# A change to a kernel

A Trainium2 kernel in raw Bass. Each change is traced through the code before it is run; then its result is given, and at the end why.

## The kernel

This version passes the check below. Parts that the changes do not touch are left out, as marked.

~~~python
from contextlib import ExitStack
from math import exp
import concourse.bass as bass
from concourse import mybir
import numpy as np
F32 = mybir.dt.float32
BF16 = mybir.dt.bfloat16
I32 = mybir.dt.int32
U8 = mybir.dt.uint8
ALU = mybir.AluOpType
ACT = mybir.ActivationFunctionType
AX_X = mybir.AxisListType.X
P = 128
B, S, D = 8, 512, 256
TB = S // P
NT = B * TB
KD = D // P
SC = 64
NH, HD = 16, 16
HH = NH // KD
NP = HH // 2
G = 4
GR = P // G
VW = HD + 1
LN_EPS = 1e-5
STAGES = ["L0_xattn", "L0_ffn", "L1_xattn", "L1_ffn", "L2_xattn", "L2_ffn", "L3_xattn", "L3_ffn"]
NE, DE = 8, 704
KE = -(-DE // P)
HE = DE // 2
MOE_TILES = 2 * B * S // P + NE - 1
E_N = 2 * KD * DE + KE * D
MOE_N = 3400
def shape_constants():
# ... lines 34 to 37 left out
    half = np.arange(2)
    for name, scale in (("of_head8", 64 ** -0.5), ("of_head4", 0.25)):
# ... lines 40 to 65 left out
def constant_columns():
    at, cols = 0, {}
# ... lines 68 to 73 left out
CONST_AT, CONST_N = constant_columns()
W_N, A_N = 9216, 17100
# ... lines 76 to 85 left out
        self.tensor, self.at, self.end = tensor, first, end
    def take(self, *shape):
        n = 1
        for s in shape:
            n *= s
        ap = self.tensor[:, self.at:self.at + n]
        self.at += n
        assert self.at <= self.end, (self.at, self.end)
        if len(shape) == 2:
            ap = ap.rearrange("p (a b) -> p a b", b=shape[1])
        elif len(shape) == 3:
            ap = ap.rearrange("p (a b c) -> p a b c", b=shape[1], c=shape[2])
        elif len(shape) == 4:
            ap = ap.rearrange("p (a b c d) -> p a b c d", b=shape[1], c=shape[2], d=shape[3])
        return ap
class Order:
    def __init__(self, eng, sem):
        self.eng, self.sem, self.base, self.k, self.i, self.per = eng, sem, 0, 0, None, 0
    def mark(self, ins):
        ins.then_inc(self.sem, 1)
        self.k += 1
    def turn(self, i, per):
        self.base, self.i, self.per, self.k = self.base + self.k, i, per, 0
# ... lines 109 to 111 left out
    def settle(self, back=0):
        v = self.base + self.k - back
        self.eng.wait_ge(self.sem, v if self.i is None else self.i * self.per + v)
class Names:
    pass
def flamingo_kernel(nc, T, out, stages):
    ctx = ExitStack()
    with ctx:
# ... lines 120 to 130 left out
            def take(name):
                if len(taken) < len(held):
                    num = held[len(taken)].num
                    nc.release_semaphore(held[len(taken)])
                    held[len(taken)] = nc.alloc_semaphore(name=name, num=num)
                else:
                    held.append(nc.alloc_semaphore(name=name))
                taken.append(held[len(taken)].num)
                numbers[k % 2] = taken
                return held[len(taken) - 1]
            return take
        x_all = sb("x_all", [P, NT + TB, D])
        consts = sb("consts", [P, CONST_N])
        ctx2T = sb("ctx2T", [P, KD, B, 2 * SC])
        tg = sb("tg", [P, 8])
        minus_half = sb("minus_half", [P, TB])
# ... lines 147 to 149 left out
        xnT = sb("xnT", [P, KD, S])
        stats = sb("stats", [P, TB, 6])
        mean_var = sb("mean_var", [P, TB, 2])
        var_eps = sb("var_eps", [P, TB])
        rstd = sb("rstd", [P, TB])
        moe_small = sb("moe_small", [P, MOE_N])
        PS = ctx.enter_context(nc.psum_tensor("PS", [P, 8, 512], F32))
        def const(name, rows=P):
            at, n = CONST_AT[name]
            return consts[0:rows, at:at + n]
        ident = const("ident")
# ... lines 161 to 167 left out
        x_updated = sem("x_updated")
        zeros_ready = sem("zeros_ready")
        sems_cleared = sem("sems_cleared")
        spare = sem("spare")
# ... lines 172 to 176 left out
        for k, name in enumerate(stages):
# ... lines 178 to 182 left out
            half = STAGES.index(name) % 2
# ... lines 184 to 204 left out
        def dve_layernorm(dve, order, s, i, last_read=None):
            for t in range(TB):
                order.mark(dve.bn_stats(stats[:, t, :], x_all[:, i * TB + t, :]))
            order.settle()
            dve.sem_inc(spare, 1)
            for t in range(TB):
                order.mark(dve.bn_aggr(mean_var[:, t, :], stats[:, t, :]))
            order.settle()
            dve.tensor_scalar(var_eps[:], mean_var[:, :, 1], LN_EPS, None, ALU.add).then_inc(s.var_ready, 1)
            dve.wait_ge(s.rstd_ready, i + 1)
            dve.wait_ge(s.xnT_psum, KD * i)
            if last_read is not None:
                dve.wait_ge(*last_read)
            for t in range(TB):
                dve.tensor_scalar(xn[:, t, :], x_all[:, i * TB + t, :], mean_var[:, t, 0:1], rstd[:, t:t + 1],
                                  ALU.subtract, ALU.mult).then_inc(s.ln_ready, 1)
# ... lines 221 to 235 left out
        LN_MARKS = 2 * TB
# ... lines 237 to 246 left out
        def pool_rstd(pool, s, i):
            pool.wait_ge(s.var_ready, i + 1)
            nc.gpsimd.tensor_tensor(rstd[:], var_eps[:], minus_half[:], ALU.pow).then_inc(s.rstd_ready, 1)
        def pe_transpose_xn(pe, s, i, banks=(0, 1), src=None, ready=None):
            src = xn if src is None else src
            for k in range(KD):
                for t in range(TB):
                    if k == 0:
                        pe.wait_ge(ready or s.ln_ready, TB * i + t + 1)
                    last = nc.tensor.transpose(PS[:, banks[k], t * P:(t + 1) * P], src[:, t, k * P:(k + 1) * P], ident)
                last.then_inc(s.xnT_psum, 1)
        def act_copy_xnT(act, s, i, banks=(0, 1)):
            for k in range(KD):
                act.wait_ge(s.xnT_psum, KD * i + k + 1)
                nc.scalar.activation(xnT[:, k, :], PS[:, banks[k], :], ACT.Copy).then_inc(s.xnT_ready, 1)
        env = Names()
        env.LN_MARKS, env.PS, env.act_copy_xnT, env.const = LN_MARKS, PS, act_copy_xnT, const
        env.ctx2T, env.dve_layernorm, env.ident, env.mean_var = ctx2T, dve_layernorm, ident, mean_var
        env.minus_half, env.nc, env.ones_bf = minus_half, nc, ones_bf
        env.pe_transpose_xn, env.pool_rstd, env.rstd, env.spare = pe_transpose_xn, pool_rstd, rstd, spare
        env.stage_start, env.stats, env.var_eps, env.x_all = stage_start, stats, var_eps, x_all
        env.x_updated, env.xn, env.xnT, env.zeros_ready = x_updated, xn, xnT, zeros_ready
        env.x_loaded = x_loaded
        env.pool_order, env.ln_stats, env.ln_variance, env.ln_apply = pool_order, ln_stats, ln_variance, ln_apply
        def load_x(sp, b):
            sp.dma_start(x_all[:, b * TB:(b + 1) * TB, :], T["x"][b].rearrange("(t p) d -> p t d", p=P)).then_inc(x_loaded[min(b, 2)], 16)
        def clear_sems(sp, k):
            for lo, hi in runs(clears[k]):
                last = sp.sem_clear(range(lo, hi))
            last.then_inc(sems_cleared, 1)
        env.clear_sems, env.sems_cleared = clear_sems, sems_cleared
        @block.sync
        def _(sp):
            for k, s in enumerate(plans):
                if k > 0:
                    sp.wait_ge(x_updated, NT * k)
                if k >= 2 and not s.handed:
                    clear_sems(sp, k)
                if s.name == "L1_xattn":
                    clear_sems(sp, k + 1)
                if k == 0:
                    for dst, src in s.first_loads:
                        sp.dma_start(dst, src).then_inc(s.keys_loaded, 16)
                    load_x(sp, 0)
                    for dst, src in s.loads:
                        sp.dma_start(dst, src).then_inc(s.weights_loaded, 16)
                    for b in range(1, B):
                        load_x(sp, b)
                for later in plans[k + 1:k + 2]:
                    for dst, src in later.first_loads:
                        sp.dma_start(dst, src).then_inc(later.keys_loaded, 16)
                    for dst, src in later.loads:
# ... lines 299 to 304 stand in the diff
                    if later.handed and later.front:
                        for entered in (s.xnT_psum, s.xnT_ready, s.ln_ready, s.rstd_ready):
                            sp.wait_ge(entered, 1)
                        clear_sems(sp, k + 1)
        @block.gpsimd
        def _(pool):
            nc.gpsimd.memset(minus_half[:], -0.5).then_inc(pool_order, 1)
            pool.wait_ge(pool_order, 1)
            order = Order(pool, pool_order)
            order.k = 1
            for s in plans:
                stage_start(pool, s)
                s.pool(pool, order, env, s)
        @block.scalar
        def _(act):
# ... lines 320 to 323 left out
            act.dma_start(tg[:, 0:4], T["g_xattn"].rearrange("(a n) -> a n", a=1).broadcast_to([P, 4])).then_inc(gates_loaded, 16)
            act.dma_start(tg[:, 4:8], T["g_ffn"].rearrange("(a n) -> a n", a=1).broadcast_to([P, 4])).then_inc(gates_loaded, 16)
            act.wait_ge(gates_loaded, 32)
            nc.scalar.activation(tg[:], tg[:], ACT.Tanh).then_inc(gates_ready, 1)
            for k in range(KD):
                act.wait_ge(ctx_psum, k + 1)
                src = PS[:, k, :].rearrange("p (b s) -> p b s", s=SC)
                for e in range(2):
                    nc.scalar.activation(ctx2T[:, k, :, e * SC:(e + 1) * SC], src, ACT.Copy).then_inc(ctx_ready, 1)
# ... lines 333 to 363 left out
    take = s.w.take
    s.wq, s.wk, s.wv, s.wo = take(KD, D), take(KD, D), take(KD, D), take(KD, D)
    s.bq, s.bk, s.bv, s.bo = take(KD), take(KD), take(D), take(D)
    s.of_head, s.minus_max, s.sums = take(2), take(KD, P), take(GR)
# ... lines 368 to 387 left out
    s.kT = take(KD, B * SC)
    s.vbd = take(B, D)
    s.max, s.maxT = take(S), take(S)
    take = s.a.take
# ... lines 392 to 394 left out
    s.mean_var, s.var_eps, s.rstd = take(NT, 2), take(NT), take(NT)
    s.probsT = take(KD, 4, S)
# ... lines 397 to 400 left out
        s.a.at = s.previous.back_end
    if s.masked:
        s.keep = take(B * SC)
# ... lines 404 to 408 left out
    s.handed = s.previous if L != "L0" else None
# ... lines 410 to 412 left out
    s.sems = {n: sem(f"{s.name}_{n}") for n in (
        "k_psum", "k_ready", "v_psum", "v_ready", "keys", "zeroed", "setup", "q_psum", "q_ready", "swap_psum", "swap_read", "q_roped",
        "scores", "max_ready", "maxT_psum", "maxT_ready", "shifted_psum", "exp_ready", "pv_psum",
        "den_psum", "recip_ready", "o_ready", "y_psum", "biased")}
# ... lines 417 to 424 left out
def wait_for(eng, sem, value):
    if not (isinstance(value, int) and value <= 0):
        eng.wait_ge(sem, value)
def all_turns(eng, turn, order=None, marks=0):
    turn(0, 0, first=True)
    with eng.Fori(0, (B - 2) // 2) as j:
        if order is not None:
            order.turn(j, 2 * marks)
        turn(2 * j + 1, 1)
        turn(2 * j + 2, 0)
    if order is not None:
        order.end((B - 2) // 2)
    turn(B - 1, 1, ahead=False)
    turn(B, 0, ahead=False, drain=True)
BANK_O, BANK_DEN, BANK_M = 4, 5, 6
def xattn_pe(pe, e, s):
    PS, nc = e.PS, e.nc
# ... lines 442 to 446 left out
        last.then_inc(s.sems["k_psum"], 1)
# ... lines 448 to 451 left out
        pe.wait_ge(s.sems["k_ready"], KD)
# ... lines 453 to 456 left out
        wait_for(pe, s.sems["v_ready"], 2 * (p - 1))
# ... lines 458 to 461 left out
        last.then_inc(s.sems["v_psum"], 1)
# ... lines 463 to 478 left out
    def scores(b, f):
# ... lines 480 to 483 left out
        wait_for(pe, s.sems["exp_ready"], 2 * (b - 1) + f)
# ... lines 485 to 496 left out
        last.then_inc(s.sems["scores"], 1)
# ... lines 498 to 500 left out
            pe.wait_ge(s.sems["v_ready"], B)
# ... lines 502 to 517 left out
    def values(b, f):
        if b == 0 and f == 0:
            pe.wait_ge(s.sems["v_ready"], B)
        pe.wait_ge(s.sems["exp_ready"], 2 * b + f + 1)
        wait_for(pe, s.sems["o_ready"], KD * b + f)
        for c in range(G):
            at = (G * f + c) * GR
# ... lines 525 to 544 left out
    if m:
        yT = routing_yT(e)
    def turn_y(b):
        pe.wait_ge(m.sems["y_ready"], TB * (b + 1))
# ... lines 549 to 569 left out
        nc.tensor.matmul(out, e.const("before"), m.picked[:, TB * NE:(2 * TB + 1) * NE], start=True, stop=False)
# ... lines 571 to 581 left out
        now, before, old, route, place = turn_of(s, n)
# ... lines 583 to 661 left out
    u.rows = T["unit_rows"].rearrange("(b t p) d -> b p t d", p=P, t=TB)
    c = Carver(small, 0, MOE_N)
    u.sum, u.minus_mean, u.ssq, u.rstd, u.n2 = (c.take(NT) for _ in range(5))
    u.rnorm, u.scale, u.norm, u.shift, u.raw, u.dots = (c.take(NT) for _ in range(6))
    u.first = c.at
    u.unit = c.take(2, TB, D)
    u.end = c.at + S
    u.sems = {n: sem(f"{s.name}_unit_{n}") for n in ("summed", "mean", "squared", "scaled", "ready", "product", "dot", "dots")}
# ... lines 670 to 680 left out
def unit_rows(act, e, u, b):
    act.wait_ge(u.sems["scaled"], b + 1)
    for t in range(TB):
        n = b * TB + t
        e.nc.scalar.activation(u.unit[:, b % 2, t, :], e.x_all[:, n, :], ACT.Identity, bias=u.shift[:, n:n + 1],
                             scale=u.scale[:, n:n + 1]).then_inc(u.sems["ready"], 1)
# ... lines 687 to 690 left out
        e.nc.scalar.activation(tile, tile, ACT.Copy, accum_out=u.raw[:, b * TB + t:b * TB + t + 1]).then_inc(u.sems["dot"], 1)
# ... lines 692 to 700 left out
def xattn_act(act, order, e, s):
    PS, nc = e.PS, e.nc
    handed = s.handed if s.front else None
# ... lines 704 to 707 left out
        act.wait_ge(s.sems["k_psum"], f + 1)
        nc.scalar.activation(s.kT[:, f, :], PS[:, s.k_bank + f, :], ACT.Identity, bias=s.bk[:, f:f + 1]).then_inc(s.sems["k_ready"], 1)
# ... lines 710 to 713 left out
    def query(b, f):
# ... lines 715 to 718 left out
        nc.scalar.activation(s.raw[:, f, :] if s.rope else s.qT[:, b % 3, f, :], PS[:, BANK_M + f, :], ACT.Identity,
                             bias=s.bq[:, f:f + 1]).then_inc(s.sems["q_ready"], 1)
    def exponentials(b, f):
        act.wait_ge(s.sems["shifted_psum"], 2 * b + f + 1)
        bias = dict(bias=s.bias_of_key[:, s.of_turn[b]:s.of_turn[b] + 1]) if s.masked else {}
        nc.scalar.activation(s.probsT[:, f, :, :], PS[:, 0:G, :], ACT.Exp, **bias).then_inc(s.sems["exp_ready"], 1)
# ... lines 725 to 729 left out
        yT = routing_yT(e)
# ... lines 731 to 756 left out
                                 bias=m.shift[:, b % 2, t:t + 1], scale=m.scale[:, b % 2, t:t + 1]).then_inc(m.sems["y_ready"], 1)
# ... lines 758 to 761 left out
                                 scale=m.res_scale[:, b % 2, t:t + 1]).then_inc(m.sems["residual"], 1)
        act.wait_ge(m.sems["residual"], TB * (b + 1))
# ... lines 764 to 804 left out
        now, before, old, route, place = turn_of(s, n)
# ... lines 806 to 840 left out
def xattn_dve(dve, order, e, s):
    PS = e.PS
    handed = s.handed if s.front else None
    def stats(b):
# ... lines 845 to 881 left out
    dve.wait_ge(s.sems["k_ready"], KD)
# ... lines 883 to 903 left out
    def place_values(p):
        dve.wait_ge(s.sems["v_psum"], p + 1)
        dve.wait_ge(s.sems["zeroed"], 2)
        src = PS[:, BANK_O + p % 2, :].rearrange("p (b j e d) -> p b j e d", b=2, e=2, d=HD)
        dst = s.vbd[:, 2 * p:2 * p + 2, :].rearrange("p b (j e d) -> p b j e d", e=2, d=HD)
        bv = s.bv.rearrange("p (o j e d) -> p o j e d", o=1, e=2, d=HD)
# ... lines 910 to 912 left out
                .then_inc(s.sems["v_ready"], 1)
# ... lines 914 to 925 left out
        dve.wait_ge(s.sems["scores"], 2 * b + f + 1)
# ... lines 927 to 1013 left out
    def norm_scales(b):
        par = b % 2
        dve.wait_ge(m.sems["norm_rstd"], b + 1)
        wait_for(dve, m.sems["residual"], TB * (b - 1))
# ... lines 1018 to 1031 left out
    dve.tensor_scalar(s.gbo, s.bo, s.gate, None, ALU.mult).then_inc(s.sems["setup"], 1)
# ... lines 1033 to 1038 left out
        now, before, old, route, place = turn_of(s, n)
        last = route and n >= B + 2
# ... lines 1041 to 1093 left out
def xattn_pool(pool, order, e, s):
# ... lines 1095 to 1105 left out
    handed = s.handed if m else None
# ... lines 1107 to 1120 left out
    pool.wait_ge(s.sems["setup"], 1)
# ... lines 1122 to 1131 left out
        wait_for(pool, m.sems["residual"], TB * (b - 1))
        nc.gpsimd.tensor_tensor(m.rstd[:, b % 2, :, :].rearrange("p c t -> p (c t)"), m.var.rearrange("p c t -> p (c t)"),
                                m.minus_half, ALU.pow).then_inc(m.sems["norm_rstd"], 1)
    def row_ends(b):
        y, par = m.y_rows[b % Y_BUFS], b % 2
        pool.wait_ge(m.sems["share_ready"], b + 1)
        pool.wait_ge(m.sems["y_ready"], TB * (b + 1))
# ... lines 1139 to 1169 left out
        nc.gpsimd.tensor_tensor(u.shift[:, c], u.minus_mean[:, c], u.scale[:, c], ALU.mult).then_inc(u.sems["scaled"], 1)
# ... lines 1171 to 1177 left out
                    .then_inc(c.sems["setup"], 1)
# ... lines 1179 to 1211 left out
    for n in range(s.turns):
        now, before, old, route, place = turn_of(s, n)
# ... lines 1214 to 1221 left out
        if place:
            if now:
                pool.wait_ge(s.sems["scores"], 2 * n + 2)
# ... lines 1225 to 1228 left out
FF = 1024
KF = FF // P
def plan_ffn1(s, T, sem, small):
    take = s.w.take
    s.w1, s.w2 = take(KD, FF), take(KF, D)
    s.sc1, s.sc2 = take(KD, FF), take(KF, D)
    s.b1, s.gamma, s.beta, s.b2 = take(KF), take(KD), take(KD), take(D)
    n = {c: T["L1_ffn_" + c] for c in ("q1", "q2", "sc1", "sc2", "b1", "gamma", "beta", "b2")}
    s.q1, s.q2 = s.w1.bitcast(I32), s.w2.bitcast(I32)
    s.loads += [(s.q1, n["q1"].rearrange("p (k n) -> p k n", k=KD)), (s.q2, n["q2"].rearrange("p (k n) -> p k n", k=KF)),
                (s.sc1.rearrange("p k n -> p (k n)"), n["sc1"].broadcast_to([P, KD * FF])),
                (s.sc2.rearrange("p k n -> p (k n)"), n["sc2"].broadcast_to([P, KF * D])),
                (s.b1, n["b1"]), (s.gamma, n["gamma"]), (s.beta, n["beta"]), (s.b2, n["b2"].broadcast_to([P, D]))]
    take = s.a.take
    s.yT = take(KF, S)
    s.a.at = s.previous.recip_end
    s.xng, s.hT = take(TB, D), take(KD, S)
# ... lines 1246 to 1291 stand in the diff
    if w == 0:
        dve.wait_ge(s.weights_loaded, 16 * len(s.loads))
        order.mark(dve.scalar_tensor_tensor(s.w1, s.q1, 128.0, s.sc1, ALU.subtract, ALU.mult))
        order.mark(dve.tensor_scalar(s.half_gate, s.gate, 0.5, None, ALU.mult))
    else:
        order.mark(dve.scalar_tensor_tensor(s.w2, s.q2, 128.0, s.sc2, ALU.subtract, ALU.mult))
        order.settle()
        dve.tensor_scalar(s.gb2, s.b2, s.half_gate, None, ALU.mult).then_inc(s.sems["setup"], 1)
def ffn1_first_norm(dve, order, e, s, i):
    dve.wait_ge(e.x_updated, s.x_before - NT + TB * (i + 1))
    for t in range(TB):
        order.mark(dve.bn_stats(e.stats[:, t, :], e.x_all[:, (B - 1 - i) * TB + t, :]))
    order.settle()
    for t in range(TB):
        order.mark(dve.bn_aggr(e.mean_var[:, t, :], e.stats[:, t, :]))
    order.settle()
    dve.tensor_scalar(e.var_eps[:], e.mean_var[:, :, 1], LN_EPS, None, ALU.add).then_inc(s.var_ready, 1)
def ffn1_second_norm(dve, order, e, s, i):
    dve.wait_ge(s.rstd_ready, i + 1)
    wait_for(dve, s.xnT_psum, KD * i)
    wait_for(dve, s.sems["residual"], 2 * i)
    for t in range(TB):
        dve.tensor_scalar(e.xn[:, t, :], e.x_all[:, (B - 1 - i) * TB + t, :], e.mean_var[:, t, 0:1], e.rstd[:, t:t + 1],
                          ALU.subtract, ALU.mult).then_inc(s.ln_ready, 1)
    dve.wait_ge(s.ln_ready, TB * (i + 1))
    for t in range(TB):
        order.mark(dve.bn_stats(e.stats[:, t, :], e.xn[:, t, :]))
    order.settle()
    for t in range(TB):
        order.mark(dve.bn_aggr(e.mean_var[:, t, :], e.stats[:, t, :]))
    order.settle()
    dve.tensor_scalar(e.var_eps[:], e.mean_var[:, :, 1], LN_EPS, None, ALU.add).then_inc(s.sems["var2_ready"], 1)
def ffn1_rows(dve, order, e, s, i):
    dve.wait_ge(s.sems["rstd2_ready"], i + 1)
    for t in range(TB):
        dve.tensor_scalar(s.hn[:, t, :], e.xn[:, t, :], e.mean_var[:, t, 0:1], e.rstd[:, t:t + 1],
# ... lines 1328 to 1347 stand in the diff
        pool.wait_ge(s.sems["var2_ready"], i + 1)
        nc.gpsimd.tensor_tensor(e.rstd[:], e.var_eps[:], e.minus_half[:], ALU.pow).then_inc(s.sems["rstd2_ready"], 1)
    front(0)
    gate = s.gate.rearrange("p (o d) -> p o d", o=1).broadcast_to([P, TB, D])
    bias = s.gb2.rearrange("p (o d) -> p o d", o=1).broadcast_to([P, TB, D])
    for i in range(B):
        tiles = e.x_all[:, (B - 1 - i) * TB:(B - i) * TB, :]
        pool.wait_ge(s.sems["hn_ready"], TB * (i + 1))
        nc.gpsimd.tensor_tensor(s.xng, e.xn[:], gate, ALU.mult).then_inc(s.sems["residual"], 1)
        pool.wait_ge(s.sems["residual"], 2 * i + 1)
# ... lines 1358 to 1363 stand in the diff
    take = s.w.take
    s.wq, s.wk, s.wv = take(KD, D), take(KD, D), take(KD, D)
    s.bq, s.bk, s.bv = take(KD), take(KD), take(D)
    s.mask = take(TB, SC)
    n = {c: T[f"{s.name}_{c}"] for c in ("wq", "wk", "wv", "bq", "bk", "bv")}
    for c, w in (("wq", s.wq), ("wk", s.wk), ("wv", s.wv)):
# ... lines 1370 to 1524 stand in the diff
        s.loads.append((s.wx[g], T[f"L2_ffn_w{n}"].rearrange("p (k n) -> p k n", k=KD)))
        s.loads.append((s.wc[g], T[f"L2_ffn_u{n}"].rearrange("p (k n) -> p k n", k=KD)))
        s.loads.append((s.bg[:, g, :], T[f"L2_ffn_b{n}"]))
    s.loads += [(s.wo, T["L2_ffn_wo"].rearrange("p (k n) -> p k n", k=KD)),
                (s.uo, T["L2_ffn_uo"].rearrange("p (k n) -> p k n", k=KD)),
                (s.bo, T["L2_ffn_bo"].broadcast_to([P, D])), (s.c0, T["L2_ffn_in_c"])]
    take = s.a.take
    s.cT = take(KD, S)
    s.gates = take(3, KD, S)
    s.a.at = s.a.end - (NT + TB) * D
    s.own = take(NT, D)
    s.last = take(TB, D)
    s.sems = {n: sem(f"{s.name}_{n}") for n in (
        "gate_psum", "gate_ready", "c_ready", "own_psum", "own_ready", "last_psum", "last_ready", "sum_ready", "pool_sum", "tanh_ready")}
    s.looks_ahead = True
    s.pe, s.act, s.dve, s.pool = ffn2_pe, ffn2_act, ffn2_dve, ffn2_pool
def ffn2_pe(pe, e, s):
    PS, nc = e.PS, e.nc
# ... lines 1543 to 1546 left out
    with pe.Fori(0, B) as i:
        pe.wait_ge(s.xnT_ready, KD * (i + 1))
# ... lines 1549 to 1574 left out
def ffn2_act(act, order, e, s):
    PS, nc = e.PS, e.nc
# ... lines 1577 to 1579 left out
    with act.Fori(0, B) as i:
        act.wait_ge(s.sems["c_ready"], i + 1)
        for g in range(3):
            for m in range(KD):
                act.wait_ge(s.sems["gate_psum"], NG * i + KD * g + m + 1)
                nc.scalar.activation(s.gates[:, g, m, :], PS[:, 2 + KD * g + m, :], ACT.Tanh if g == 2 else ACT.Sigmoid,
                                     bias=s.bg[:, g, m:m + 1]).then_inc(s.sems["gate_ready"], 1)
# ... lines 1587 to 1598 left out
        last = e.PS[:, 2:4, :].rearrange("p b (t d) -> p (b t) d", d=D)
# ... lines 1600 to 1616 left out
    PS = e.PS
# ... lines 1618 to 1644 left out
Y_BUFS = 3
# ... lines 1646 to 1649 left out
    m.hT = c.take(2, KE, P)
# ... lines 1651 to 1653 left out
    m.stats, m.mean_var = c.take(TB, 6), c.take(TB, 2)
    m.var, m.rstd, m.minus_half, m.minus_gate = c.take(2, TB), c.take(2, 2, TB), c.take(2 * TB), c.take(1)
    m.scale = m.rstd[:, :, 1, :]
# ... lines 1657 to 1662 left out
    m.pos, m.next, m.ahead = c.take(TB * NE), c.take(NE), c.take(NE)
# ... lines 1664 to 1670 left out
    m.sems = {n: sem(f"{s.name}_{n}") for n in (
        "norm_var", "norm_rstd", "norm_ready", "y_ready", "residual", "yT_psum", "yT_ready", "lr_psum", "lr_ready",
        "xn_shift", "diff_ready", "ratio_ready", "share_ready", "picked", "ranks_psum", "ranks_ready", "slots", "meta_ready")}
# ... lines 1674 to 1684 left out
def plan_moe(s, T, sem, small):
# ... lines 1686 to 1688 left out
    first = W_N - 2 * E_N
# ... lines 1690 to 1747 left out
def moe_pe(pe, e, s):
# ... lines 1749 to 1759 left out
    def widen(j):
# ... lines 1761 to 1766 left out
        for g in range(2):
            for half in range(2):
                for k in range(KD):
                    at = (g * KD + k) * DE + half * HE
# ... lines 1771 to 1782 left out
    def narrow(j):
# ... lines 1784 to 1786 left out
        for n in range(KE):
            at = 2 * KD * DE + n * D
# ... lines 1789 to 1803 left out
def moe_act(act, order, e, s):
# ... lines 1805 to 1826 left out
    def silu(j):
        for half in range(2):
            act.wait_ge(s.sems["up_psum"], 2 * j + half + 1)
            wait_for(act, s.sems["hT_psum"], 2 * (j - 1))
            nc.scalar.activation(m.h[:, j % 2, half * HE:(half + 1) * HE], PS[:, 1 + half, 0:HE], ACT.Silu)\
                .then_inc(s.sems["silu_ready"], 1)
# ... lines 1833 to 1929 left out
CH, CD = 8, 64
# ... lines 1931 to 1996 left out
LIGHT_STEPS = B * CT
HEAVY_STEPS = 2 * LIGHT_STEPS
SCORE_STEP = LIGHT_STEPS // 2 + 2
RANK_STEP = SCORE_STEP + 1
RANKS_PER_STEP = 3
# ... lines 2002 to 2688 left out
~~~

## The check

Each version is built for the chip and then run in the instruction-level simulator with its race detector on. The run must end, and the outputs must be finite and agree with the reference within bounds. A version can fail by a data race, a semaphore race, a deadlock, NaN or inf, wrong values, a read of memory that it has not written, or a refusal by the build. The simulator fills memory that was never written with NaN and refuses most reads of bytes that still belong to an earlier tile.

## Change 1, to the kernel above

~~~diff
--- before.py
+++ after.py
@@ -299,6 +299,10 @@
                         sp.dma_start(dst, src).then_inc(later.weights_loaded, 16)
                     if later.early_sync_program:
                         later.early_sync_program(sp, env, later)
+                if s.name == "L1_ffn":
+                    for entered, at in ((s.sems["up_psum"], 1), (s.xnT_ready, 1), (s.var_ready, 2), (s.rstd_ready, 1)):
+                        sp.wait_ge(entered, at)
+                    clear_sems(sp, k + 1)
                 if s.sync_program:
                     s.sync_program(sp, env, s)
                 for later in plans[k + 1:k + 2]:
@@ -1246,46 +1250,90 @@
     s.a.at = s.previous.a.at
     s.hn, s.gb2, s.half_gate = take(TB, D), take(D), take(1)
     s.sems = {n: sem(f"{s.name}_{n}") for n in (
-        "setup", "var2_ready", "rstd2_ready", "hn_ready", "up_psum", "y_ready", "down_psum", "residual")}
+        "setup", "var2_ready", "rstd2_ready", "hn_ready", "up_psum", "y_ready", "down_psum", "residual", "added")}
     s.handed = s.previous
     s.pe, s.act, s.dve, s.pool = ffn1_pe, ffn1_act, ffn1_dve, ffn1_pool
 def ffn1_front_pe(pe, e, s, i):
     e.pe_transpose_xn(pe, s, i, src=s.hn, ready=s.sems["hn_ready"])
 def ffn1_pe(pe, e, s):
     PS, nc = e.PS, e.nc
+    x = s.next
+    def up(i, n):
+        if n >= 2:
+            pe.wait_ge(s.sems["y_ready"], KF * i + n - 1)
+        for k in range(KD):
+            last = nc.tensor.matmul(PS[:, 2 + n % 2, :], s.w1[:, k, n * P:(n + 1) * P], s.hT[:, k, :],
+                                    start=k == 0, stop=k == KD - 1)
+        last.then_inc(s.sems["up_psum"], 1)
+    def down(i, t):
+        wait_for(pe, s.sems["added"], TB * i + t - 1)
+        pe.wait_ge(s.sems["y_ready"], KF * (i + 1))
+        for n in range(KF):
+            last = nc.tensor.matmul(PS[:, 6 + t % 2, 0:D], s.yT[:, n, t * P:(t + 1) * P], s.w2[:, n, :],
+                                    start=n == 0, stop=n == KF - 1)
+        last.then_inc(s.sems["down_psum"], 1)
     for i in range(B):
         pe.wait_ge(s.xnT_ready, KD * (i + 1))
-        for n in range(KF):
-            if n >= 4:
-                pe.wait_ge(s.sems["y_ready"], KF * i + n - 3)
-            for k in range(KD):
-                last = nc.tensor.matmul(PS[:, 2 + n % 4, :], s.w1[:, k, n * P:(n + 1) * P], s.hT[:, k, :],
-                                        start=k == 0, stop=k == KD - 1)
-            last.then_inc(s.sems["up_psum"], 1)
-        for t in range(TB):
-            if t == TB - 1 and i + 1 < B:
-                ffn1_front_pe(pe, e, s, i + 1)
-            pe.wait_ge(e.x_updated, s.x_before + TB * i + max(t - 1, 0))
-            pe.wait_ge(s.sems["y_ready"], KF * (i + 1))
-            for n in range(KF):
-                last = nc.tensor.matmul(PS[:, 6 + t % 2, 0:D], s.yT[:, n, t * P:(t + 1) * P], s.w2[:, n, :],
-                                        start=n == 0, stop=n == KF - 1)
-            last.then_inc(s.sems["down_psum"], 1)
+        for n in range(4):
+            up(i, n)
+        if i > 0:
+            xattn2_turn_rows(pe, e, x, i - 1)
+        for n in range(4, 6):
+            up(i, n)
+        if i > 0:
+            xattn2_scores(pe, e, x, i - 1)
+        for n in range(6, KF):
+            up(i, n)
+        if i == 0:
+            xattn2_keys(pe, e, x)
+        down(i, 0)
+        if i == 0:
+            xattn2_queries_of_keys(pe, e, x, 0)
+            xattn2_queries_of_keys(pe, e, x, 1)
+        else:
+            xattn2_turn_probs(pe, e, x, i - 1)
+        down(i, 1)
+        if i == 0:
+            xattn2_queries_of_keys(pe, e, x, 2)
+            xattn2_values_of_keys(pe, e, x, 0)
+        else:
+            xattn2_out(pe, e, x, i - 1)
+        down(i, 2)
+        if i == 0:
+            xattn2_values_of_keys(pe, e, x, 1)
+            pe.wait_ge(x.sems["v_ready"], B // 2)
+        else:
+            pe.wait_ge(e.x_updated, s.x_before + 2 * TB * i)
+        if i + 1 < B:
+            ffn1_front_pe(pe, e, s, i + 1)
+        down(i, 3)
 def ffn1_act(act, order, e, s):
     PS, nc = e.PS, e.nc
+    x = s.next
     act.wait_ge(s.weights_loaded, 16 * len(s.loads))
     def front(i):
         for k in range(KD):
             act.wait_ge(s.xnT_psum, KD * i + k + 1)
             nc.scalar.activation(s.hT[:, k, :], PS[:, k, :], ACT.Identity, bias=s.beta[:, k:k + 1],
                                  scale=s.gamma[:, k:k + 1]).then_inc(s.xnT_ready, 1)
+    def silu(i, n):
+        act.wait_ge(s.sems["up_psum"], KF * i + n + 1)
+        if n == 0:
+            wait_for(act, s.sems["down_psum"], TB * i)
+        nc.scalar.activation(s.yT[:, n, :], PS[:, 2 + n % 2, :], ACT.Silu, bias=s.b1[:, n:n + 1]).then_inc(s.sems["y_ready"], 1)
     front(0)
     for i in range(B):
-        for n in range(KF):
-            act.wait_ge(s.sems["up_psum"], KF * i + n + 1)
-            if n == 0:
-                wait_for(act, s.sems["down_psum"], TB * i)
-            nc.scalar.activation(s.yT[:, n, :], PS[:, 2 + n % 4, :], ACT.Silu, bias=s.b1[:, n:n + 1]).then_inc(s.sems["y_ready"], 1)
+        for n in range(4):
+            silu(i, n)
+        if i > 0:
+            xattn2_copy_rows(act, e, x, i - 1)
+        for n in range(4, KF):
+            silu(i, n)
+        if i == 0:
+            xattn2_copy_keys(act, e, x)
+        else:
+            xattn2_exponentials(act, e, x, i - 1)
+            xattn2_copy_probs(act, e, x, i - 1)
         if i + 1 < B:
             front(i + 1)
 def ffn1_weights(dve, order, e, s, w):
@@ -1328,20 +1376,42 @@
                           ALU.subtract, ALU.mult).then_inc(s.sems["hn_ready"], 1)
 def ffn1_dve(dve, order, e, s):
     PS = e.PS
+    x = s.next
+    def add_down(i, t):
+        dve.wait_ge(s.sems["down_psum"], TB * i + t + 1)
+        if t == 0:
+            dve.wait_ge(s.sems["residual"], 2 * (i + 1))
+        tile = e.x_all[:, (B - 1 - i) * TB + t, :]
+        dve.scalar_tensor_tensor(tile, PS[:, 6 + t % 2, 0:D], s.half_gate, tile, ALU.mult, ALU.add)\
+            .then_inc(s.sems["added"], 1)
     for i in range(B):
+        if i > 0:
+            xattn2_norm(dve, order, e, x, i - 1)
         if i + 1 < B:
             ffn1_first_norm(dve, order, e, s, i + 1)
+        if i > 0:
+            xattn2_rows(dve, e, x, i - 1)
+        if i + 1 < B:
             ffn1_second_norm(dve, order, e, s, i + 1)
             ffn1_rows(dve, order, e, s, i + 1)
-        for t in range(TB):
-            dve.wait_ge(s.sems["down_psum"], TB * i + t + 1)
-            if t == 0:
-                dve.wait_ge(s.sems["residual"], 2 * (i + 1))
-            tile = e.x_all[:, (B - 1 - i) * TB + t, :]
-            dve.scalar_tensor_tensor(tile, PS[:, 6 + t % 2, 0:D], s.half_gate, tile, ALU.mult, ALU.add)\
-                .then_inc(e.x_updated, 1)
+        if i > 0:
+            xattn2_shift(dve, order, e, x, i - 1)
+            xattn2_sums(dve, order, e, x, i - 1)
+        else:
+            xattn2_masks(dve, order, e, x)
+        add_down(i, 0)
+        add_down(i, 1)
+        if i > 0:
+            xattn2_add(dve, e, x, i - 1)
+        else:
+            xattn2_add_bias(dve, e, x, 0)
+        add_down(i, 2)
+        if i == 0:
+            xattn2_add_bias(dve, e, x, 1)
+        add_down(i, 3)
 def ffn1_pool(pool, order, e, s):
     nc = e.nc
+    x = s.next
     pool.wait_ge(s.sems["setup"], 1)
     def front(i):
         e.pool_rstd(pool, s, i)
@@ -1358,6 +1428,8 @@
         order.mark(nc.gpsimd.tensor_tensor(s.xng, s.xng, bias, ALU.add))
         order.settle()
         nc.gpsimd.tensor_tensor(tiles, tiles, s.xng, ALU.add).then_inc(s.sems["residual"], 1)
+        if i > 0:
+            xattn2_power(pool, e, x, i - 1)
         if i + 1 < B:
             front(i + 1)
 def plan_xattn2(s, T, sem, small):
@@ -1370,155 +1442,190 @@
         s.loads.append((w, n[c].rearrange("p (k n) -> p k n", k=KD)))
     s.loads += [(s.bq, n["bq"]), (s.bk, n["bk"]), (s.bv, n["bv"].broadcast_to([P, D])),
                 (s.mask.bitcast(I32), T["mask_L2"].rearrange("(t p) s -> p t s", p=P))]
+    s.a.at = s.a.at + KF * S
     take = s.a.take
     s.keep, s.bias = take(TB, SC), take(TB, SC)
+    s.rows = take(TB, D)
+    s.mean_var, s.var_eps, s.rstd = take(TB, 2), take(TB), take(TB)
     s.kT = take(KD, B * SC)
     s.bq_wide = take(KD, P)
     s.qk = take(KD, B * SC)
     s.qk_bias = take(B * SC)
     s.v = take(B, D)
-    s.sc, s.probs = take(2, TB, SC), take(2, TB, SC)
+    s.sc, s.probs = take(TB, SC), take(TB, SC)
     s.maxes, s.sums, s.scale = take(TB), take(TB), take(TB)
     s.probsT = take(TB, P)
+    s.handed = s.previous
     s.sems = {n: sem(f"{s.name}_{n}") for n in (
-        "k_psum", "k_ready", "qk_psum", "qk_ready", "v_psum", "v_ready", "setup", "scores", "shifted_ready",
-        "exp_ready", "pT_psum", "pT_ready", "out_psum", "scaled")}
-    s.pe, s.act, s.dve, s.pool = xattn2_pe, xattn2_act, xattn2_dve, xattn2_pool
-def xattn2_pe(pe, e, s):
-    PS, nc = e.PS, e.nc
+        "k_psum", "k_ready", "qk_psum", "qk_ready", "v_psum", "v_ready", "scores", "shifted_ready",
+        "exp_ready", "pT_psum", "pT_ready", "out_psum")}
+    s.pe, s.act, s.dve, s.pool = xattn2_last_pe, xattn2_last_act, xattn2_last_dve, xattn2_last_pool
+X2_BANK_S, X2_BANK_PT = 4, 5
+def xattn2_keys(pe, e, s):
+    pe.wait_ge(e.sems_cleared, s.k - 1)
+    pe.sem_inc(e.spare, 1)
     pe.wait_ge(s.weights_loaded, 16 * len(s.loads))
     for f in range(KD):
         for k in range(KD):
-            last = nc.tensor.matmul(PS[:, f, :], s.wk[:, k, f * P:(f + 1) * P], e.ctx2T[:, k, :, 0:SC],
-                                    start=k == 0, stop=k == KD - 1)
+            last = e.nc.tensor.matmul(e.PS[:, 4 + f, :], s.wk[:, k, f * P:(f + 1) * P], e.ctx2T[:, k, :, 0:SC],
+                                      start=k == 0, stop=k == KD - 1)
         last.then_inc(s.sems["k_psum"], 1)
-    pe.wait_ge(s.sems["k_ready"], KD + 1)
-    for f in range(KD + 1):
+def xattn2_queries_of_keys(pe, e, s, f):
+    if f == 0:
+        pe.wait_ge(s.sems["k_ready"], KD + 1)
+    if f == 2:
+        pe.wait_ge(s.sems["qk_ready"], 1)
+    for k in range(KD):
+        lhsT = s.wq[:, k, f * P:(f + 1) * P] if f < KD else s.bq_wide[:, k, :]
+        last = e.nc.tensor.matmul(e.PS[:, 4 + f % 2, :], lhsT, s.kT[:, k, :], start=k == 0, stop=k == KD - 1)
+    last.then_inc(s.sems["qk_psum"], 1)
+def x2_value_bank(b):
+    return (0, 0, 1, 1, 5, 5, 4, 4)[b]
+def xattn2_values_of_keys(pe, e, s, half):
+    for b in range(half * B // 2, (half + 1) * B // 2):
+        if b >= B // 2:
+            pe.wait_ge(s.sems["qk_ready"], 2 if x2_value_bank(b) == 5 else 3)
         for k in range(KD):
-            lhsT = s.wq[:, k, f * P:(f + 1) * P] if f < KD else s.bq_wide[:, k, :]
-            last = nc.tensor.matmul(PS[:, 2 + f, :], lhsT, s.kT[:, k, :], start=k == 0, stop=k == KD - 1)
-        last.then_inc(s.sems["qk_psum"], 1)
-    for b in range(B):
-        if b >= 2:
-            pe.wait_ge(s.sems["v_ready"], b - 1)
+            last = e.nc.tensor.matmul(e.PS[0:SC, x2_value_bank(b), b % 2 * D:(b % 2 + 1) * D], e.ctx2T[:, k, b, 0:SC], s.wv[:, k, :],
+                                      start=k == 0, stop=k == KD - 1)
+        if b % 2 == 1:
+            last.then_inc(s.sems["v_psum"], 1)
+def xattn2_turn_rows(pe, e, s, j):
+    e.pe_transpose_xn(pe, s, j, src=s.rows)
+def xattn2_scores(pe, e, s, j):
+    b = B - 1 - j
+    pe.wait_ge(s.sems["qk_ready"], KD + 1)
+    pe.wait_ge(s.xnT_ready, KD * (j + 1))
+    if j == 0:
+        pe.wait_ge(s.sems["v_ready"], B)
+    wait_for(pe, s.sems["shifted_ready"], j)
+    for t in range(TB):
         for k in range(KD):
-            last = nc.tensor.matmul(PS[0:SC, 5 + b % 2, 0:D], e.ctx2T[:, k, b, 0:SC], s.wv[:, k, :],
-                                    start=k == 0, stop=k == KD - 1)
-        last.then_inc(s.sems["v_psum"], 1)
-    pe.wait_ge(s.sems["setup"], 1)
-    e.pe_transpose_xn(pe, s, 0)
-    def turn(i, par, first=False, ahead=True, drain=False):
-        if not drain:
-            pe.wait_ge(s.xnT_ready, KD * (i + 1))
-            wait_for(pe, s.sems["shifted_ready"], i - 1)
-            for t in range(TB):
-                for k in range(KD):
-                    rhs = s.qk[:, k, :].rearrange("p (b s) -> p b s", s=SC)[:, bass.ds(i, 1), :]
-                    last = nc.tensor.matmul(PS[:, 2 + par, t * SC:(t + 1) * SC], e.xnT[:, k, t * P:(t + 1) * P], rhs,
-                                            start=k == 0, stop=k == KD - 1)
-            last.then_inc(s.sems["scores"], 1)
-        if not first:
-            pe.wait_ge(s.sems["exp_ready"], i)
-            pe.sem_inc(e.spare, 1)
-            for t in range(TB):
-                last = nc.tensor.transpose(PS[0:SC, 4, t * P:(t + 1) * P], s.probs[:, 1 - par, t, :], e.ident)
-            last.then_inc(s.sems["pT_psum"], 1)
-        if ahead:
-            e.pe_transpose_xn(pe, s, i + 1)
-        if not first:
-            pe.wait_ge(s.sems["pT_ready"], i)
-            pe.wait_ge(e.x_updated, s.x_before + TB * (i - 1))
-            pe.sem_inc(e.spare, 1)
-            for t in range(TB):
-                last = nc.tensor.matmul(PS[:, 5 + t // 2, t % 2 * D:(t % 2 + 1) * D], s.probsT[0:SC, t, :],
-                                        s.v[0:SC, bass.ds(i - 1, 1), :], start=True, stop=True)
-                if t % 2 == 1:
-                    last.then_inc(s.sems["out_psum"], 1)
-    all_turns(pe, turn)
-def xattn2_act(act, order, e, s):
-    PS, nc = e.PS, e.nc
+            last = e.nc.tensor.matmul(e.PS[:, X2_BANK_S, t * SC:(t + 1) * SC], e.xnT[:, k, t * P:(t + 1) * P],
+                                      s.qk[:, k, b * SC:(b + 1) * SC], start=k == 0, stop=k == KD - 1)
+    last.then_inc(s.sems["scores"], 1)
+def xattn2_turn_probs(pe, e, s, j):
+    pe.wait_ge(s.sems["exp_ready"], j + 1)
+    wait_for(pe, s.sems["pT_ready"], j)
+    for t in range(TB):
+        last = e.nc.tensor.transpose(e.PS[0:SC, X2_BANK_PT, t * P:(t + 1) * P], s.probs[:, t, :], e.ident)
+    last.then_inc(s.sems["pT_psum"], 1)
+def xattn2_out(pe, e, s, j):
+    pe.wait_ge(s.sems["pT_ready"], j + 1)
+    for t in range(TB):
+        last = e.nc.tensor.matmul(e.PS[:, t // 2, t % 2 * D:(t % 2 + 1) * D], s.probsT[0:SC, t, :], s.v[0:SC, B - 1 - j, :],
+                                  start=True, stop=True)
+        if t % 2 == 1:
+            last.then_inc(s.sems["out_psum"], 1)
+def xattn2_copy_keys(act, e, s):
+    act.wait_ge(e.sems_cleared, s.k - 1)
+    act.sem_inc(e.spare, 1)
     act.wait_ge(s.weights_loaded, 16 * len(s.loads))
     for f in range(KD):
         act.wait_ge(s.sems["k_psum"], f + 1)
-        nc.scalar.activation(s.kT[:, f, :], PS[:, f, :], ACT.Identity, bias=s.bk[:, f:f + 1]).then_inc(s.sems["k_ready"], 1)
+        e.nc.scalar.activation(s.kT[:, f, :], e.PS[:, 4 + f, :], ACT.Identity, bias=s.bk[:, f:f + 1]).then_inc(s.sems["k_ready"], 1)
     for f in range(KD + 1):
         act.wait_ge(s.sems["qk_psum"], f + 1)
-        nc.scalar.activation(s.qk[:, f, :] if f < KD else s.qk_bias, PS[:, 2 + f, :], ACT.Copy).then_inc(s.sems["qk_ready"], 1)
-    e.act_copy_xnT(act, s, 0)
-    def turn(i, par, first=False, ahead=True, drain=False):
-        if not first:
-            act.wait_ge(s.sems["pT_psum"], i)
-            nc.scalar.activation(s.probsT[0:SC, :, :], PS[0:SC, 4, :].rearrange("p (t n) -> p t n", n=P), ACT.Copy)\
-                .then_inc(s.sems["pT_ready"], 1)
-        if ahead:
-            act.wait_ge(s.sems["scores"], i + 1)
-            e.act_copy_xnT(act, s, i + 1)
-        if not drain:
-            act.wait_ge(s.sems["shifted_ready"], i + 1)
-            wait_for(act, s.sems["scaled"], i - 1)
-            nc.scalar.activation(s.probs[:, par, :, :], s.sc[:, par, :, :], ACT.Exp).then_inc(s.sems["exp_ready"], 1)
-    all_turns(act, turn)
-def xattn2_dve(dve, order, e, s):
-    PS = e.PS
+        e.nc.scalar.activation(s.qk[:, f, :] if f < KD else s.qk_bias, e.PS[:, 4 + f % 2, :], ACT.Copy).then_inc(s.sems["qk_ready"], 1)
+def xattn2_copy_rows(act, e, s, j):
+    wait_for(act, s.sems["scores"], j)
+    e.act_copy_xnT(act, s, j)
+def xattn2_exponentials(act, e, s, j):
+    act.wait_ge(s.sems["shifted_ready"], j + 1)
+    wait_for(act, s.sems["pT_psum"], j)
+    e.nc.scalar.activation(s.probs, s.sc, ACT.Exp).then_inc(s.sems["exp_ready"], 1)
+def xattn2_copy_probs(act, e, s, j):
+    act.wait_ge(s.sems["pT_psum"], j + 1)
+    wait_for(act, s.sems["out_psum"], 2 * j)
+    e.nc.scalar.activation(s.probsT[0:SC, :, :], e.PS[0:SC, X2_BANK_PT, :].rearrange("p (t n) -> p t n", n=P), ACT.Copy)\
+        .then_inc(s.sems["pT_ready"], 1)
+def xattn2_masks(dve, order, e, s):
+    dve.wait_ge(e.sems_cleared, s.k - 1)
+    dve.sem_inc(e.spare, 1)
     dve.wait_ge(s.weights_loaded, 16 * len(s.loads))
     dve.tensor_copy(s.bq_wide, s.bq.rearrange("p (k o) -> p k o", o=1).broadcast_to([P, KD, P])).then_inc(s.sems["k_ready"], 1)
     order.mark(dve.tensor_scalar(s.keep, s.mask.bitcast(I32), 0.0, None, ALU.not_equal))
     order.settle()
     order.mark(dve.tensor_scalar(s.bias, s.keep, 1.0, 1e9, ALU.subtract, ALU.mult))
-    for b in range(B):
-        dve.wait_ge(s.sems["v_psum"], b + 1)
-        dve.tensor_tensor(s.v[0:SC, b, :], PS[0:SC, 5 + b % 2, 0:D], s.bv[0:SC, :], ALU.add).then_inc(s.sems["v_ready"], 1)
-    dve.wait_ge(s.sems["qk_ready"], KD + 1)
-    dve.wait_ge(s.sems["v_ready"], B)
-    dve.sem_inc(s.sems["setup"], 1)
-    e.dve_layernorm(dve, order, s, 0)
-    def turn(i, par, first=False, ahead=True, drain=False):
-        if ahead:
-            e.dve_layernorm(dve, order, s, i + 1)
-        if not drain:
-            dve.wait_ge(s.sems["scores"], i + 1)
-            wait_for(dve, s.sems["exp_ready"], i - 1)
-            wait_for(dve, s.sems["shifted_ready"], i)
-            sc = s.sc[:, par, :, :]
-            qk_bias = s.qk_bias.rearrange("p (b s) -> p b s", s=SC)[:, bass.ds(i, 1), :].broadcast_to([P, TB, SC])
-            order.mark(dve.tensor_tensor(sc, PS[:, 2 + par, 0:TB * SC].rearrange("p (t s) -> p t s", s=SC), qk_bias, ALU.add))
-            order.settle()
-            order.mark(dve.tensor_tensor(sc, sc, s.keep, ALU.mult))
-            order.settle()
-            order.mark(dve.tensor_tensor(sc, sc, s.bias, ALU.add))
-            order.settle()
-            order.mark(dve.tensor_reduce(s.maxes, sc, AX_X, ALU.max))
-            order.settle()
-            dve.tensor_tensor(sc, sc, s.maxes.rearrange("p (t o) -> p t o", o=1).broadcast_to([P, TB, SC]), ALU.subtract)\
-                .then_inc(s.sems["shifted_ready"], 1)
-        if not first:
-            dve.wait_ge(s.sems["exp_ready"], i)
-            dve.wait_ge(e.x_updated, s.x_before + TB * (i - 1))
-            order.mark(dve.tensor_reduce(s.sums, s.probs[:, 1 - par, :, :], AX_X, ALU.add))
-            order.settle()
-            order.mark(dve.reciprocal(s.scale, s.sums))
-            order.settle()
-            dve.sem_inc(s.sems["scaled"], 1)
-            order.mark(dve.tensor_scalar(s.scale, s.scale, s.gate, None, ALU.mult))
-            order.settle()
-            for t in range(TB):
-                dve.wait_ge(s.sems["out_psum"], 2 * (i - 1) + t // 2 + 1)
-                tile = e.x_all[:, (i - 1) * TB + t, :]
-                dve.scalar_tensor_tensor(tile, PS[:, 5 + t // 2, t % 2 * D:(t % 2 + 1) * D], s.scale[:, t:t + 1], tile,
-                                         ALU.mult, ALU.add).then_inc(e.x_updated, 1)
-    all_turns(dve, turn, order, e.LN_MARKS + 7)
-def xattn2_pool(pool, order, e, s):
-    e.pool_rstd(pool, s, 0)
-    def turn(i, par, first=False, ahead=True, drain=False):
-        if ahead:
-            e.pool_rstd(pool, s, i + 1)
-    all_turns(pool, turn)
+def xattn2_add_bias(dve, e, s, half):
+    for b in range(half * B // 2, (half + 1) * B // 2):
+        dve.wait_ge(s.sems["v_psum"], b // 2 + 1)
+        dve.tensor_tensor(s.v[0:SC, b, :], e.PS[0:SC, x2_value_bank(b), b % 2 * D:(b % 2 + 1) * D], s.bv[0:SC, :], ALU.add)\
+            .then_inc(s.sems["v_ready"], 1)
+def xattn2_norm(dve, order, e, s, j):
+    dve.wait_ge(s.previous.sems["added"], TB * (j + 1))
+    for t in range(TB):
+        order.mark(dve.bn_stats(e.stats[:, t, :], e.x_all[:, (B - 1 - j) * TB + t, :]))
+    order.settle()
+    for t in range(TB):
+        order.mark(dve.bn_aggr(s.mean_var[:, t, :], e.stats[:, t, :]))
+    order.settle()
+    dve.tensor_scalar(s.var_eps, s.mean_var[:, :, 1], LN_EPS, None, ALU.add).then_inc(s.var_ready, 1)
+def xattn2_power(pool, e, s, j):
+    if j == 0:
+        pool.wait_ge(e.sems_cleared, s.k - 1)
+        pool.sem_inc(e.spare, 1)
+    pool.wait_ge(s.var_ready, j + 1)
+    e.nc.gpsimd.tensor_tensor(s.rstd, s.var_eps, e.minus_half[:], ALU.pow).then_inc(s.rstd_ready, 1)
+def xattn2_rows(dve, e, s, j):
+    dve.wait_ge(s.rstd_ready, j + 1)
+    wait_for(dve, s.xnT_psum, KD * j)
+    for t in range(TB):
+        dve.tensor_scalar(s.rows[:, t, :], e.x_all[:, (B - 1 - j) * TB + t, :], s.mean_var[:, t, 0:1], s.rstd[:, t:t + 1],
+                          ALU.subtract, ALU.mult).then_inc(s.ln_ready, 1)
+def xattn2_shift(dve, order, e, s, j):
+    b = B - 1 - j
+    dve.wait_ge(s.sems["scores"], j + 1)
+    qk_bias = s.qk_bias[:, b * SC:(b + 1) * SC].rearrange("p (o s) -> p o s", o=1).broadcast_to([P, TB, SC])
+    order.mark(dve.tensor_tensor(s.sc, e.PS[:, X2_BANK_S, 0:TB * SC].rearrange("p (t s) -> p t s", s=SC), qk_bias, ALU.add))
+    order.settle()
+    order.mark(dve.tensor_tensor(s.sc, s.sc, s.keep, ALU.mult))
+    order.settle()
+    order.mark(dve.tensor_tensor(s.sc, s.sc, s.bias, ALU.add))
+    order.settle()
+    order.mark(dve.tensor_reduce(s.maxes, s.sc, AX_X, ALU.max))
+    order.settle()
+    dve.tensor_tensor(s.sc, s.sc, s.maxes.rearrange("p (t o) -> p t o", o=1).broadcast_to([P, TB, SC]), ALU.subtract)\
+        .then_inc(s.sems["shifted_ready"], 1)
+def xattn2_sums(dve, order, e, s, j):
+    dve.wait_ge(s.sems["exp_ready"], j + 1)
+    order.mark(dve.tensor_reduce(s.sums, s.probs, AX_X, ALU.add))
+    order.settle()
+    order.mark(dve.reciprocal(s.scale, s.sums))
+    order.settle()
+    order.mark(dve.tensor_scalar(s.scale, s.scale, s.gate, None, ALU.mult))
+    order.settle()
+def xattn2_add(dve, e, s, j):
+    for t in range(TB):
+        dve.wait_ge(s.sems["out_psum"], 2 * j + t // 2 + 1)
+        tile = e.x_all[:, (B - 1 - j) * TB + t, :]
+        dve.scalar_tensor_tensor(tile, e.PS[:, t // 2, t % 2 * D:(t % 2 + 1) * D], s.scale[:, t:t + 1], tile,
+                                 ALU.mult, ALU.add).then_inc(e.x_updated, 2)
+def xattn2_last_pe(pe, e, s):
+    xattn2_turn_rows(pe, e, s, B - 1)
+    xattn2_scores(pe, e, s, B - 1)
+    xattn2_turn_probs(pe, e, s, B - 1)
+    xattn2_out(pe, e, s, B - 1)
+def xattn2_last_act(act, order, e, s):
+    xattn2_copy_rows(act, e, s, B - 1)
+    xattn2_exponentials(act, e, s, B - 1)
+    xattn2_copy_probs(act, e, s, B - 1)
+def xattn2_last_dve(dve, order, e, s):
+    xattn2_norm(dve, order, e, s, B - 1)
+    xattn2_rows(dve, e, s, B - 1)
+    xattn2_shift(dve, order, e, s, B - 1)
+    xattn2_sums(dve, order, e, s, B - 1)
+    xattn2_add(dve, e, s, B - 1)
+def xattn2_last_pool(pool, order, e, s):
+    xattn2_power(pool, e, s, B - 1)
 GATES = ("f", "i", "c")
 def plan_ffn2(s, T, sem, small):
+    s.w.at = s.w.at + 2 * KD * FF
     take = s.w.take
     s.wx = [take(KD, D) for _ in GATES]
     s.wc = [take(KD, D) for _ in GATES]
     s.wo, s.uo = take(KD, D), take(KD, D)
+    s.w.at = s.previous.previous.w.at
     s.bg = take(3, KD)
     s.bo, s.c0 = take(D), take(KD)
     for g, n in enumerate(GATES):
~~~

### Trace

1. Hunks in order.
 - Sync program: at L1_ffn it waits up_psum≥1, xnT_ready≥1, var_ready≥2, rstd_ready≥1, then `clear_sems(sp, k + 1)`.
 - plan_ffn1: adds "added".
 - ffn1_pe: up ring shrinks to banks 2 and 3; L2_xattn work for turn i-1 is interleaved; down uses banks 6 and 7.
 - ffn1_act, ffn1_dve, ffn1_pool: the same interleave; x_updated moves from ffn1 to `xattn2_add`, by 2.
 - plan_xattn2: activation carve moves by KF*S; rows, mean_var, var_eps, rstd are added; sc and probs become single; `s.handed = s.previous`.
 - xattn2 functions are split; the stage keeps only turn j=7.
 - plan_ffn2: weights skip 2*KD*FF words, and `s.w.at` is then reset for the small ones.

2. Up ring. Banks 2+n%2. PE waits y_ready ≥ 8i+n-1 for n≥2, so the silu of n-2 is complete. For n=0 and 1 of i+1, PE has passed down(i,0), which waited y_ready≥8(i+1). Closed.

3. Down ring. down(i,t) waits added ≥ 4i+t-1. Bank 6+t%2 was last used by global index 4i+t-2, whose add gives added=4i+t-1. The count fits. Residual: DVE waits 2(i+1) at t=0, and Pool's last tiles write gives it. Closed.

4. Turn i=0, banks 4 and 5. Keys use 4 and 5; ACT copies them and raises k_ready by 2, DVE's bq_wide gives 1, and PE waits 3. f=0 writes bank 4, f=1 bank 5, f=2 bank 4 after qk_ready≥1. Values half 0 use banks 0,0,1,1. Banks 0 and 1 last held ffn1's transposed rows, read by front(0) on ACT; PE waited xnT_ready≥2 before up(0,0). Half 1 uses bank 5 (b=4,5) after qk_ready≥2, then bank 4 (b=6,7) after qk_ready≥3. PE then waits v_ready≥4 before front_pe(1) writes banks 0 and 1. DVE's additions of half 0 come after add_down(0,1), which needs only down(0,1); v_psum 1 and 2 come from half 0. No cycle.

5. Two matmul groups share bank 0: b=0 columns 0..255, b=1 columns 256..511. The Trainium skill's PSUM page says first_mm clears the bank's bits but not its data. b=0's group is finished before b=1 starts, so nothing is lost. v_psum rises after odd b, so no DVE read meets PE in that bank. For half 1, DVE reads bank 5 while PE writes bank 4: distinct.

6. Does turn 0 deadlock on ACT? Its order is front(0), eight silus, copy_keys, front(1). copy_keys needs k_psum (after up(0,7)) and qk_psum 3, which PE emits after down(0,1). down(0,1) waits added≥0. down(0,2) waits added≥1, which needs DVE's add_down(0,0), preceded by first_norm(1), second_norm(1), rows(1) and masks. second_norm(1) waits rstd_ready≥2, given by Pool's front(1), which follows Pool turn 0. It also waits xnT_psum≥2 and residual≥2. rows(1) waits rstd2_ready≥2. All of them run without PE. masks waits for weights and sems_cleared.

7. sems_cleared ≥ s.k-1 for L2_xattn. SP waits up_psum≥1, xnT_ready≥1, var_ready≥2 and rstd_ready≥1 of ffn1. var_ready 2 comes from first_norm(1), before masks. PE has passed up(0,0) by then, so no wait depends on the clear. Is the count k-1 right? Clears happen for k≥2 stages once each; when stage k's clear is done, the count is k-1. `if k >= 2 and not s.handed: clear_sems(sp, k)` now skips L2_xattn because handed is set. Does the generic `if later.handed and later.front:` clear it twice? ffn1 also has handed, and the visible clear at "L1_xattn" is separate, so `front` must be false or unset for such stages; its definition is left out. L1_xattn is index 2, ffn1 index 3, L2_xattn index 4, needing 3 clears (2, 3, 4). The counts fit.

8. Does the clear meet earlier users of those numbers? Numbers alternate by k%2, so L2_xattn shares with L1_xattn (k=2). SP has waited x_updated ≥ 32·3 before ffn1. The four entered waits show that PE, ACT, DVE and Pool are each inside ffn1: up_psum by PE, xnT_ready by ACT, rstd_ready by Pool. DVE may run first_norm(0) inside L1_xattn, but first_norm(1) is called only in ffn1_dve; var_ready≥2 marks that. Pool's front(0) follows `pool.wait_ge(s.sems["setup"], 1)` in ffn1_pool. ACT's front(0) and PE's up(0,0) lie in ffn1's own programs. Every engine thus has its L1_xattn waits behind it.

9. When do loads for L2_xattn start? `for later in plans[k + 1:k + 2]` issues them in SP's iteration for ffn1, whose top waits x_updated. The second such loop, after `s.sync_program`, issues no loads. Does the weights_loaded semaphore get incremented before this clear? If L2's weights_loaded were in the cleared set, the loads at the top of the iteration would be wiped. The L1_xattn branch uses clear at its top for k+1, before loads; the new clear comes after the `later.loads` loop. Yet the existing `handed and front` clear also sits after loads, and the original cleared L2_xattn at k=4, after loads issued at k=3. So weights_loaded cannot be within clears[k]. Closed.

10. Where do L2_xattn's weights land? s.w of k=4 shares the half of L1_xattn (finished) by parity; wq, wk, wv take 3·512, small. ffn1's weights are w1 and w2 (2048 each) plus sc1 and sc2, 8192 of 9216 words. The plan_ffn2 move is then for L2_ffn: ffn2 (k=5) shares the half of ffn1 (k=3). Its loads are issued in SP's iteration 4, after x_updated ≥ 32·4=128.

11. x_updated now. xattn2_add increments by 2 per tile, 4 tiles, 8 batches: 64 in all, equal to two stages. After j, it is x_before+8(j+1). SP's wait at k=4 is NT·4=128, which is x_before+32 if x_before of ffn1 is 96: reached after j=3, i.e. during ffn1's turn i=4. So ffn2's loads go out while ffn1 still uses w1 and w2. That explains `s.w.at = s.w.at + 2 * KD * FF`: KD*FF=2048, so 4096 words are skipped, and the big weights go over sc1 and sc2, dead after dequantisation. Sizes: wx 3·512, wc 3·512, wo and uo 1024: 4096 words, exactly sc1 and sc2 (4096..8192). Then `s.w.at = s.previous.previous.w.at`, past ffn1's b1, gamma, beta and b2 (8192+8+2+2+256=8460). bg 6, bo 256, c0 2: 8724 ≤ 9216. Closed. The base is the same only if ffn1's carver has no other changes; plan_ffn1 resets `s.a.at`, not w.

12. Did the dequantisation of w2 finish before? `s.gb2` setup precedes x work. The ffn2 loads at 128 lie long after. But what else does SP do at k=4: s.handed set, no clear; ffn2 is k=5, cleared at k=5 when x_updated≥160, i.e. after j=7 completes, ffn1 and L2_xattn both done. Its numbers match ffn1's. ffn1's last waits are earlier than that for all engines? At x_updated=160 DVE has finished L2; PE, ACT and Pool have supplied it: Pool's final wait var_ready is met. ACT's copy_probs is the last. Closed.

13. Do ffn2's first reads of `gate` or the stage's `s.gate` matter? Gates come from tg. L2_xattn's s.gate is seemingly a tg slice; unseen, unchanged.

14. Activation space: s.a of L2_xattn. a half of A_N? A_N=17100. `s.a.at + KF * S` skips yT (4096). Remaining: keep, bias 512; rows 1024; mean_var, var_eps, rstd 16; kT 1024; bq_wide 256; qk 1024; qk_bias 512; v 2048; sc, probs 512; maxes, sums, scale 12; probsT 512. Sum 7452; plus 4096 = 11548. ffn1's xng and hT start at `s.previous.recip_end`, and xng 1024, hT 1024; then hn, gb2, half_gate are at `s.previous.a.at`: 1024+256+1. Where these offsets fall is left out (plan for L1_xattn, and whether both stages share one a region). L1_xattn takes probsT 4096, ... so recip_end and a.at plausibly sit above 11548, and the deliberate skip of yT alone suggests it. Not decidable here; ffn2's own at a.end-(36·256=9216) → 7884, overlapping L2_xattn's tail: who writes own, and when?

15. ffn2's own is first written by its programs, which each engine enters after its L2 last part. stage_start waits, left out, presumably on x_updated; `looks_ahead = True` existed before, with own at the same place. Earlier L2 layout ran to about 7452-1040+512=6924 words, below 7884. Now L2 occupies 4096..11548, so if ffn2 looks ahead and writes own (7884 on) before L2's turn 7 ends, v, qk or probs may be overwritten. ffn2 writes own from PSUM own_psum per batch, inside its loop, and own_psum needs xnT of ffn2 that DVE normalises after finishing L2's `xattn2_add`. DVE's program order puts it after the last use; own needs own_psum, which PE gives after out. c0 and cT: cT at 0..1024, over ffn1's yT, whose last read is down(7,3), before added=32, before the norm of j=7. Closed by the data chain.

16. Middle turn i=3, deadlock trace. PE: up(0..3); turn_rows(2) waits ln_ready≥9..12, from DVE rows(2), which needs rstd_ready 3 by Pool power(2) in Pool's turn 3, after Pool's residual(3), needing hn_ready≥16, from DVE rows of turn 2. Pool power(2) also needs var_ready 3 from DVE norm(2), first in DVE turn 3. Then Pool front(4) needs var_ready 5 of ffn1, by first_norm(4), placed before xattn2_rows. Good. xng and xn: second_norm(4) waits residual≥8, given by Pool turn 3. Good. PE up(4,5) needs y_ready 8i+3,+4: silus 2 and 3 precede ACT copy_rows. Silu 4 onward follows copy_rows(2), which needs xnT_psum, given before up(4). scores(2) needs xnT_ready 6; up(6) needs y_ready 8i+5, silu 4: fine.

17. DVE turn 3: shift(2) needs scores 3; sums(2) needs exp_ready 3, ACT after all silus; add_down(3,0),(3,1); add(2) needs out_psum, after down(3,1) on PE. down(3,1) waits added≥12: met. turn_probs(2) precedes down(3,1), waits exp_ready 3. PE then waits x_updated ≥ 96+24, after add(2), after down(3,2). down(3,2) waits added≥13: add_down(3,0). Then front_pe(4) on banks 0 and 1, free since add(2) has read them. front_pe(4) needs hn_ready 20, given. No cycle.

18. Banks 0 and 1 in turn 3: turn_rows(2) writes them after front_pe(3)'s copy (xnT_ready wait at turn top); out(2) writes them after PE's scores waited on xattn xnT_ready. Bank 4 scores(2) waits shifted_ready≥2; j=0 waits v_ready≥8. Bank 5 turn_probs(0) follows v_ready 8. hT: front(4) on ACT overwrites hT after xnT_psum of front_pe(4), past up(3,7). Closed.

19. Same-engine hazards: var_eps/rstd of x are separate from e's. e.stats: xattn2_norm writes stats, settles and aggregates, settles; then first_norm writes stats. masks: bias marked without settle; its reader in shift(0) follows many settles in turn 1 that count order. v readers wait v_ready. s.probs overwrite by exp(j+1): sums(j) read precedes DVE's shift(j+1), on which ACT waits by shifted_ready, with settles. sc overwrite: exp(j) complete by sums' exp_ready wait. mean_var overwrite by norm(j+1) after rows(j): no direct wait but add_down later waits on PE work descended from ln_ready. s.scale in sums(j+1) against add(j) reads: `PE waits x_updated`, chaining to later DVE waits. s.maxes, rewritten after shift(j)'s last: exp_ready chain. tiles: norm(j) waits added; add reads x_all afterwards, with rows(j) completed through ln_ready to PE. Closed.

20. Batch order. ffn2 reads x in its own order, from 0 upward, after all batches; turn 7 is batch 0, done last. ffn2's stage start and x_before: L2 x_before 128, ffn2 160. If ffn2 waits x_before, total 160. Does a looks_ahead norm of batch 0 occur on DVE before x_updated is complete? `looks_ahead` may wait per batch with x_before-NT+..; the left-out lines decide, and an ffn2 wait of the form x_before-NT+4 would be met early. ffn2's DVE part comes after DVE's add(7) in program order, which is no wait. In ffn2 PE and ACT read x only through xn. Nothing printed shows a breach.

21. s.next, s.previous and s.k are names not printed; `s.previous` is used already, and the others lie in left-out planning lines that the diff does not touch. Operands: Pool touches SBUF only; activation writes qk_bias full tile; scalar_tensor_tensor has one PSUM input. All legal.

22. Weighing. Waits, banks and counts close. The open points are the unprinted offsets of hn, xng and hT against L2_xattn's 4096..11548 words. The riskiest new access is ffn2's early weight load at x_updated 128 during ffn1, closed by `s.w.at = s.w.at + 2 * KD * FF`, which sends it onto the dead scales. The forecast is a pass.

Verdict before the run: it passes the check (chance of passing: 71 in 100).

### Result

The version passed the check. It also gave the right result on a Trainium2 chip.

## Why change 1 passed

A near version failed with a semaphore race:

~~~text
SemaphoreRace: Pool (I-931) waits for semaphore $125 L2_xattn_var_ready >= 1 but is not ordered after SP (I-238) (cleared it to 0), which can make it false again: on hardware the wait may pass before that, after it, or never.
~~~

From that version to this one (the hunks that bear on the fault; 3 others are left out):

~~~diff
--- before.py
+++ after.py
@@ -1560,4 +1563,7 @@
     dve.tensor_scalar(s.var_eps, s.mean_var[:, :, 1], LN_EPS, None, ALU.add).then_inc(s.var_ready, 1)
 def xattn2_power(pool, e, s, j):
+    if j == 0:
+        pool.wait_ge(e.sems_cleared, s.k - 1)
+        pool.sem_inc(e.spare, 1)
     pool.wait_ge(s.var_ready, j + 1)
     e.nc.gpsimd.tensor_tensor(s.rstd, s.var_eps, e.minus_half[:], ALU.pow).then_inc(s.rstd_ready, 1)
~~~

The version holds because each engine that takes up L2_xattn work inside `ffn1` is ordered after SP's `clear_sems(sp, k + 1)`. The easiest place to break is Pool. Its first such wait is `pool.wait_ge(s.var_ready, j + 1)` in `xattn2_power`, called at i = 1 with j = 0, so it asks for 1.

The passing version puts `pool.wait_ge(e.sems_cleared, s.k - 1)` and `pool.sem_inc(e.spare, 1)` before it. With L2_xattn at index 4 the wait asks for 3, the count after the clears of stages 2, 3 and 4.

The near version lacked this block. The message names exactly that wait, Pool (I-931) on `L2_xattn_var_ready >= 1`, against SP (I-238), which cleared it. DVE did wait for the clear in `xattn2_masks` before its own increment. That orders the increment, not Pool's wait: a value left in $125 from an earlier user can satisfy Pool before the clear, so `rstd` could be computed from unwritten `var_eps`. Which earlier semaphore used $125 is not printed, and that chip outcome is not run.

SP's own four waits before the clear, `var_ready` at 2 among them, show that each engine has entered `ffn1`. The deciding rule, that a wait must not be left unordered with a clear that can undo it, comes from the message.

The trace in hindsight. The forecast was right. Steps 7 and 8 decided the clear: the target 3 and the four entry waits recount correctly. But steps 6 and 7 tied `sems_cleared` only to `masks`, and no step quoted Pool's guard in `xattn2_power`, the line that the near version proves necessary.

Step 6 is false in "All of them run without PE": `wait_for(dve, s.xnT_psum, KD * i)` at i = 1 needs 2 increments, which PE gives with turn 0's transposes; the deadlock finding survives.

Steps 7, 9, 14, 15 and 20 leaned on left-out lines: `front`, the contents of `clears`, the activation offsets, the writers of `own` and ffn2's starting wait. The pass settles, for the simulator, that none of these fails; the chip's right result agrees.

To carry over. When a stage's work is moved into an earlier stage and its reused semaphores are cleared there, check for every engine that its first wait on them is ordered after the clear, even where the engine that increments them already waits.
